# A change to a kernel

A Trainium2 kernel in raw Bass. Each change is traced through the code before it is run; then its result is given, and at the end why.

## The inputs

From the reference program:

~~~python
kernel_name = 'mk_conv_preact_d2_conv_nchw128_r2_985831'
~~~

The reference program's inputs, by name, type and shape:

~~~text
x: float32 [16, 64, 64, 64]
L0_conv_w_in: float32 [128, 64]
L0_conv_b_in: float32 [128]
L0_conv_kg_w1: float32 [128, 128]
L0_conv_kg_b1: float32 [128]
L0_conv_kg_w2: float32 [1152, 128]
L0_conv_kg_b2: float32 [1152]
L0_conv_w_out: float32 [64, 128]
L0_conv_b_out: float32 [64]
L1_conv_w_off: float32 [18, 64, 3, 3]
L1_conv_b_off: float32 [18]
L1_conv_w_mask: float32 [9, 64, 3, 3]
L1_conv_b_mask: float32 [9]
L1_conv_w_def: float32 [64, 64, 3, 3]
L1_conv_w_1x1: float32 [64, 91, 1, 1]
L1_conv_b_1x1: float32 [64]
L1_conv_bn_gamma: float32 [64]
L1_conv_bn_beta: float32 [64]
L1_conv_bn_mean: float32 [64]
L1_conv_bn_var: float32 [64]
~~~

## The kernel

This version passes the check below. Parts that the changes do not touch are left out, as marked.

~~~python
from contextlib import ExitStack
import concourse.bass as bass
from concourse import mybir
F32 = mybir.dt.float32
I32 = mybir.dt.int32
ALU = mybir.AluOpType
ACT = mybir.ActivationFunctionType
B, C, H, W = 16, 64, 64, 64
HID = 2 * C
PIX = H * W
KK = 9
CH = 512
NCH = PIX // CH
ROWS = CH // W
TILES = CH // 128
NT = PIX // 128
PW = W + 2
TR = H + 1
REC = 2 * C
OM = 41
MROW = 32
# ... lines 22 to 32 left out
    ((1, "taps 0"), (2, "taps 1"), (3, "first_offsets 2"), (5, "first_offsets 3"), (5, "convolve 2"), (6, "first_pixels 1"), (6, "exp"),
     (6, "first_offsets 4"), (7, "ln"), (7, "x_stats"), (7, "first_points 2"), (8, "tanh"), (8, "first_offsets 5"), (KK, "first_pixels 2")),
    ((1, "project"), (1, "taps 0"), (2, "taps 1"), (3, "residual"), (3, "first_offsets 6"), (4, "first_offsets 7"), (5, "first_pixels 3"),
     (5, "convolve 2"), (6, "exp"), (6, "first_points 3"), (7, "ln"), (7, "x_stats"), (8, "tanh"), (8, "finish")),
    ((1, "project"), (1, "taps 0"), (2, "taps 1"), (4, "residual"), (5, "convolve 2"), (6, "exp"), (6, "first_points 4"),
     (7, "ln"), (7, "x_stats"), (8, "tanh"), (8, "finish")),
)
PLAN_NORM = ((1, "project"), (1, "x_mean"), (3, "x_var"), (4, "residual"), (4, "group_mean"), (5, "x_norm"),
             (6, "group_var"), (6, "hidden_units"), (7, "kernel_taps"), (8, "finish"), (8, "normalise"), (KK, "kernels"))
PLAN_PREPARE = (
    ((1, "last_row"), (1, "to_table 0"), (2, "offsets 0"), (3, "to_table 1"), (3, "offsets 1"),
     (4, "to_table 2"), (5, "to_pixels 0"), (5, "to_table 3"), (6, "offsets 2"),
     (7, "offsets 3"), (8, "to_table 4"), (8, "finish"), (KK, "to_pixels 1")),
    ((1, "offsets 4"), (2, "offsets 5"), (2, "to_table 5"), (3, "to_pixels 2"), (4, "offsets 6"), (4, "to_table 6"),
     (5, "offsets 7"), (6, "to_table 7"), (7, "to_pixels 3"), (8, "finish")),
    ((1, "points 0"), (2, "points 1"), (2, "next_indices"), (3, "points 2"), (4, "hidden 0"), (5, "hidden 1"),
     (6, "hidden 2"), (7, "hidden 3"), (8, "finish")),
)
def is_first(n):
    return isinstance(n, int) and n == 0
def group(b, g, plan, sample, steps):
    done = 0
    for units, step in plan:
        if units > done:
            sample(b, g, done, units)
            done = units
        name, _, number = step.partition(" ")
        if name in steps:
            steps[name](b, g, int(number or 0))
    if done < KK:
        sample(b, g, done, KK)
GN_STEPS = 7
MEAN, VAR, POOL, UNITS, KERN = 400, 401, 402, 403, 404
MATH_STEPS = 17
IDX_STEP = 11
THROTTLE = {0: 1, 2: 2, 4: 3, 6: 4, 7: 5}
REC_SLOT = 16 * NCH // 2
LAST = (TR * PW - PIX) // 2
FIRST_ROWS = 16
# ... lines 72 to 77 stand in the diff
def build(nc, ins, out):
    table = nc.dram_tensor("patch_table", (2 * TR, PW, REC), F32).ap()
    table_rows = table.rearrange("r x d -> (r x) d")
    x = ins["x"].rearrange("b c h w -> b c (h w)")
    y = out.rearrange("b c h w -> b c (h w)")
    with ExitStack() as ctx:
        def sb(name, shape, dt=F32):
            return ctx.enter_context(nc.sbuf_tensor(name, shape, dt))
        def ps(name):
            return ctx.enter_context(nc.psum_tensor(name, [128, CH], F32))
        def sem(name):
            return ctx.enter_context(nc.semaphore(name))
        ident = sb("ident", [128, 128])
        pair2 = sb("pair2", [128, 128])
        grid = sb("grid", [128, NT, 2 * KK])
        base = sb("base", [128, B])
        w_in = sb("w_in", [128, HID])
        w_out = sb("w_out", [HID, 2 * C])
        kg_w1 = sb("kg_w1", [HID, HID])
        kg_w2 = sb("kg_w2", [HID, KK, HID])
        w_om = sb("w_om", [128, 6, OM])
        w_1x1a = sb("w_1x1a", [C, C])
        w_last = sb("w_last", [C + OM, C])
        vec = sb("vec", [128, 8])
        b_1x1 = sb("b_1x1", [C, 1])
        kg_b2 = sb("kg_b2", [HID, KK])
        w_pair = sb("w_pair", [128, PAIRS, C])
        eps_c = sb("eps_c", [128, 1])
        tanh_c = sb("tanh_c", [128, 1])
        half_c = sb("half_c", [128, 1])
        one_c = sb("one_c", [128, 1])
        half_bom = sb("half_bom", [OM, 1])
        bn_scale = sb("bn_scale", [C, 1])
        bn_shift = sb("bn_shift", [C, 1])
        bn_tmp = sb("bn_tmp", [C, 1])
        stat0 = sb("stat0", [128, NCH, 6])
# ... lines 114 to 119 left out
        xb = sb("xb", [128, 2, PIX])
        xh = sb("xh", [128, PW, PW])
        n0_z = sb("n0_z", [128, 2, CH])
        n0, zs, oc = n0_z, n0_z[0:C, 0, :], n0_z[0:C, 1, :]
# ... lines 124 to 126 left out
        uc = sb("uc", [128, 2, CH])
# ... lines 128 to 135 left out
        np1 = sb("np1", [128, PW, PW])
        np_runs = np1[:, :, :].rearrange("p r x -> p (r x)")
        rec = sb("rec", [128, 2, TILES, REC])
        rec_all = sb("rec_all", [128, 2 * REC])
        rec_l, side_idx = rec_all[0:LAST, :], rec_all[127:128, 0:128].bitcast(I32)
        omc = sb("omc", [OM, 2, CH])
        px = sb("px", [128, NT, OM])
        pt = sb("pt", [128, NT, 2 * KK])
        fl = sb("fl", [128, NT, 2 * KK])
        w0 = sb("w0", [128, NT, 2 * KK])
        ti = w0[:, :, :].bitcast(I32)
        cat = sb("cat", [128, 2, PIX])
        idx = sb("idx", [128, 2 * NCH, KK, TILES], I32)
        wgt = sb("wgt", [128, 2 * NCH, KK, TILES, 4])
        w_def = wgt[:, :, :, :, :].rearrange("p g k t d -> p (g k t d)")[0:C, 0:KK * C]
        ixu = sb("ixu", [128, 2, KK, TILES], I32)
        gat = sb("gat", [128, KK + 1, TILES * 2 * REC])
        pairs = sb("pairs", [128, PAIRS, TILES, 2 * C])
        single = sb("single", [128, TILES // 2, 2 * C])
        val = sb("val", [128, 2, CH])
        mish = [uc, gat[:, 1, :].rearrange("p (j c) -> p j c", j=2)]
        def stage(c):
            return gat[:, 2 + c // 2, c % 2 * CH:(c % 2 + 1) * CH]
# ... lines 159 to 165 left out
        rstd1 = wgt_ps[:, CH - 1:CH]
# ... lines 167 to 170 left out
        side_in = [sem(f"side_in{i}") for i in range(SIDES)]
# ... lines 172 to 174 left out
        x_in = [sem("x_in_lower"), sem("x_in_upper")]
# ... lines 176 to 183 left out
        tr_mm, rec_done, rec_dve = sem("tr_mm"), sem("rec_done"), sem("rec_dve")
        rec_out = [sem("rec_out0"), sem("rec_out1")]
# ... lines 186 to 193 left out
        zs_done, oc_done, oc_out = sem("zs_done"), sem("oc_done"), sem("oc_out")
# ... lines 195 to 198 left out
        LATE = {
            "w_out": w_out[:, :], "w_om": w_om[:, :, :], "w_def": w_def, "w_1x1a": w_1x1a[:, :], "w_cat": w_last[C:C + OM, :],
            "b_1x1": b_1x1[:, :], "grid": grid[:, :, :], "base": base[:, :],
        }
        ALL_WEIGHTS = 16 * len(WEIGHTS)
        ALL_LATE = 16 * len(LATE)
        b_in, kg_b1, b_out = vec[:, 0:1], vec[:, 1:2], vec[:, 2:3]
        b_om, gamma, beta = vec[0:OM, 3:4], vec[0:C, 4:5], vec[0:C, 5:6]
        bn_mean, bn_var = vec[0:C, 6:7], vec[0:C, 7:8]
        def span(c):
            return bass.ds(c * CH, CH)
        def steps_ps(n):
            return (tap_ps[0], tap_ps[1])[n] if isinstance(n, int) and n < 2 else tr_ps
        def hidden_ps(n, j):
            return (z_ps, tap_ps[0])[j] if isinstance(n, int) and n == 1 else (xh_ps, yo_ps)[j]
        def inner(buf, lo, hi, r0, c0):
            return buf[lo:hi, bass.ds(r0, ROWS), c0:c0 + W]
        block = ctx.enter_context(nc.Block())
        @block.sync
        def _(sp):
            sp.sem_inc(rec_out[0], 16)
            sp.sem_inc(rec_out[1], 16)
            sp.sem_inc(last_out, 16)
            sp.sem_inc(oc_out, 16)
            def load_x(n, h):
                if not is_first(n):
                    sp.wait_ge(x_in[h], n * 16)
                sp.dma_start(xb[C * h:C * h + C, n % 2, :], x[n, :, :] if isinstance(n, int) else x[bass.ds(n, 1), :, :].rearrange("o c p -> (o c) p")).then_inc(x_in[h], 16)
            def store_last(n):
# ... lines 228 to 239 stand in the diff
                else:
# ... lines 241 to 250 stand in the diff
                sp.dma_start(tile, ins[name]).then_inc(weights_in, 16)
            for name, tile in LATE.items():
                sp.dma_start(tile, ins[name]).then_inc(late_in, 16)
            load_x(0, 0)
            sp.wait_ge(cleared, 2)
            zero_runs = table_rows[TR * PW:, :].rearrange("(a p n) d -> a p (n d)", a=2, p=65)
            zeros = np_runs[0:65, 0:zero_runs.shape[2]]
            for a in range(2):
                sp.dma_start(zero_runs[a], zeros).then_inc(border_out, 16)
            for h in (1, 0):
                load_x(1, h)
            for c in range(0, NCH):
                if c == 6:
                    store_last(0)
                first_chunk(c)
            def side_rows(q, lo, hi):
                if lo == 0:
                    sp.wait_ge(summed, q * KK)
                    if q < NCH:
                        for i, (g0, groups) in enumerate(FIRST_GROUPS):
                            if g0 <= q < g0 + groups:
                                sp.wait_ge(first_math, i * MATH_STEPS + IDX_STEP)
                    elif q % NCH == 1:
                        sp.wait_ge(math, q // NCH * MATH_STEPS + IDX_STEP)
                    if q % NCH == 1:
                        sp.wait_ge(rec_out[0], q // NCH * REC_SLOT + (REC_SLOT + 16))
                        sp.wait_ge(rec_out[1], q // NCH * REC_SLOT + (REC_SLOT + 16))
                        sp.wait_ge(last_out, q // NCH * 16 + 32)
                        if q < NCH:
                            sp.wait_ge(border_out, 32)
                if lo == 0:
                    sp.dma_start(side_idx[0:1, :], idx[:, q % (2 * NCH), KK - 1, TILES - 1]).then_inc(side_row, 16)
                    sp.wait_ge(side_row, (q // 2 + 1) * 16)
                for p0 in range(lo, hi, 8):
                    _, rows = nc.values_load_multi_w_load_instructions(
                        side_idx[0:1, p0:p0 + 8], engines=[mybir.EngineType.SP], min_val=0, max_val=2 * TR * PW - 2,
                        skip_runtime_bounds_check_because="the points are clipped to the padded image, so each index is a row of the table")
                    for i, row in enumerate(rows):
                        p = p0 + i
                        sp.dma_start(gat[p:p + 1, KK, (TILES - 1) * 2 * REC:TILES * 2 * REC],
                                     table_rows[bass.ds(row, 2), :].rearrange("(o r) d -> o (r d)", o=1)).then_inc(side_in[q // 2 % SIDES], 16)
            def image(b, more, load):
                q = b * NCH
                if load:
# ... lines 295 to 326 stand in the diff
                image(b, True, True)
            image(B - 2, True, False)
            image(B - 1, False, False)
            sp.wait_ge(oc_out, 16 * (B * NCH + 1))
            sp.wait_ge(rec_out[0], B * REC_SLOT + 16)
            sp.wait_ge(rec_out[1], B * REC_SLOT + 16)
            sp.wait_ge(last_out, 16 * (B + 1))
            sp.wait_ge(border_out, 32)
        @block.gpsimd
        def _(pool):
            pool.memset(xh[:, :, :], 0.0).then_inc(cleared, 1)
            pool.memset(np1[:, :, :], 0.0).then_inc(cleared, 1)
            pool.wait_ge(border_out, 32)
            def image(b):
                pool.wait_ge(rec_out[0], b * REC_SLOT + (REC_SLOT + 16))
                pool.wait_ge(rec_out[1], b * REC_SLOT + (REC_SLOT + 16))
                pool.wait_ge(last_out, b * 16 + 32)
                for two in range(0, NCH // 2):
                    for i in range(2):
                        q = b * NCH + two * 2 + i
                        pool.wait_ge(ixu_done, q + 1)
                        for k in range(KK):
                            if k in THROTTLE:
                                pool.wait_ge(tap_mm, q * GROUPS + THROTTLE[k])
                            last = i == 1 and k == KK - 1
                            for t in range(TILES - 1 if last else TILES):
                                pool.indirect_dma_start(gat[:, KK if last else k, t * 2 * REC:(t + 1) * 2 * REC], None, table_rows,
                                                        bass.IndirectOffsetOnAxis(ixu[:, i, k, t:t + 1], 0)).then_inc(gathered[k], 16)
            for b in range(0, B):
                image(b)
        @block.tensor
        def _(pe):
            pe.sem_inc(xh_mm, 2)
            pe.sem_inc(yo_mm, 2)
            pe.sem_inc(tr_mm, 2)
            pe.sem_inc(px_mm, 2)
            pe.sem_inc(tap_mm, GROUPS)
            pe.sem_inc(z_mm, 2)
# ... lines 365 to 384 left out
            def banks_free(n):
                pe.wait_ge(x1_done, n * NCH + 1)
                pe.wait_ge(rec_done, n * NCH + 1)
# ... lines 388 to 422 left out
            def last_row(n):
                pe.wait_ge(np_done, n * 2 + 2)
                for t in range(2):
                    m = pe.transpose(xh_ps[0:LAST, (t + 1) * REC:(t + 2) * REC], np_runs[:, PIX + t * LAST:PIX + (t + 1) * LAST], ident[:, :])
                m.then_inc(last_mm, 1)
            def to_table(n, c, kernels_of=None):
# ... lines 429 to 433 left out
                pe.wait_ge(rec_done, q + 1)
                for t in range(TILES):
                    m = pe.transpose(tr_ps[:, t * 128:(t + 1) * 128], np_runs[:, c * CH + t * 128:c * CH + (t + 1) * 128], ident[:, :])
                m.then_inc(tr_mm, 1)
            def first_table(c):
# ... lines 439 to 446 left out
                else:
                    pe.wait_ge(rec_done, ACT_COPIES[c - 2] + REC0)
                bank = (tr_ps, z_ps)[c % 2]
                for t in range(TILES):
                    m = pe.transpose(bank[:, t * 128:(t + 1) * 128], np_runs[:, c * CH + t * 128:c * CH + (t + 1) * 128], ident[:, :])
# ... lines 452 to 457 left out
            def offsets(n, c, j, lo=0, hi=6):
                for i in range(lo, hi):
                    m = pe.matmul((om_ps, yo_ps)[j][0:OM, :], w_om[:, i, :], inner(np1, 0, 128, c * ROWS + 2 * (i // 3), i % 3),
# ... lines 461 to 463 left out
            def to_pixels(n, s):
                pe.wait_ge(om_done, n * NCH + s * 2 + 2)
                for t in range(2 * TILES):
                    m = pe.transpose(xh_ps[:, t * OM:(t + 1) * OM], omc[:, t // TILES, t % TILES * 128:(t % TILES + 1) * 128], ident[0:OM, 0:OM])
                m.then_inc(px_mm, 2)
            def first_pixels(n, c):
# ... lines 470 to 473 left out
                for t in range(TILES):
                    m = pe.transpose(xh_ps[:, t * OM:(t + 1) * OM], omc[:, c % 2, t * 128:(t + 1) * 128], ident[0:OM, 0:OM])
                m.then_inc(px_mm, 1)
            def transposes(q, p):
                pe.wait_ge(summed, q * KK + (KK + min(2 * p + 2, KK)))
                for t in range(TILES if p < PAIRS else TILES // 2):
                    m = pe.transpose(tap_ps[p % 2][:, t * 128:(t + 1) * 128], pairs[:, p, t, :] if p < PAIRS else single[:, t, :], ident[:, :])
                m.then_inc(tap_mm, 1)
            def product(b, g, p):
# ... lines 483 to 486 left out
                else:
                    pe.matmul(z_ps[0:C, :], w_last[:, :], cat[0:C + OM, b % 2, span(g)], start=False, stop=True).then_inc(z_mm, 1)
            def sample(b, g, lo=0, hi=KK):
                q = b * NCH + g
                for k in range(lo, hi):
# ... lines 492 to 500 left out
            warm_up(CH, 3)
# ... lines 502 to 544 left out
            pe.wait_ge(rec_done, ACT_COPIES[NCH - 1] + REC0)
# ... lines 546 to 549 left out
            def image(b, more, further):
                steps = {"taps": lambda b, g, i: taps(b + 1, g, i), "project": lambda b, g, i: project(b + 1, g - 1),
                         "group_mean": lambda b, g, i: group_mean(b + 1), "group_var": lambda b, g, i: group_var(b + 1),
                         "last_row": lambda b, g, i: last_row(b + 1), "to_table": lambda b, g, i: to_table(b + 1, i, b + 2 if further else None),
                         "offsets": lambda b, g, i: offsets(b + 1, i, i % 2), "to_pixels": lambda b, g, i: to_pixels(b + 1, i)} if more else {}
# ... lines 555 to 575 left out
            for b in range(0, B - 2):
                image(b, True, True)
            image(B - 2, True, False)
            image(B - 1, False, False)
        @block.scalar
        def _(act):
            act.sem_inc(xh_done, 2)
            act.sem_inc(px_done, 1)
            act.sem_inc(tap_done, 2)
            act.sem_inc(zs_done, 1)
            act.sem_inc(rec_done, REC0)
            act.sem_inc(om_act, 2)
# ... lines 588 to 605 left out
                                   ACT.Identity, bias=b_in).then_inc(xh_done, 1)
            def exp(n, s, buf=0):
                u = mish[buf]
                for j in range(2):
                    act.wait_ge(clip, n * NCH + s * 2 + (j + 1))
                    act.activation(u[:, j, :], u[:, j, :], ACT.Exp).then_inc(exp_done, 1)
            def ln(n, s, buf=0):
                u = mish[buf]
                for j in range(2):
                    act.wait_ge(exp_done, n * NCH + s * 2 + (j + 1))
                    act.activation(u[:, j, :], u[:, j, :], ACT.Ln, bias=one_c[:, :]).then_inc(ln_done, 1)
            def tanh(n, s, buf=0):
                u = mish[buf]
                for j in range(2):
                    act.wait_ge(ln_done, n * NCH + s * 2 + (j + 1))
                    act.activation(u[:, j, :], u[:, j, :], ACT.Tanh).then_inc(tanh_done, 1)
            def group_var(n):
                act.wait_ge(gn_pe, n * 2 + 2)
                act.activation(std1[:, :], xh_ps[:, 1:2], ACT.Sqrt, bias=eps_c[:, :]).then_inc(gn_act, 1)
            def normalise(n):
                act.wait_ge(gn_dve, n * GN_STEPS + 6)
                for r0, r1, done in ((0, FIRST_ROWS, np_first), (FIRST_ROWS, H, np_done)) if n == 0 else ((0, H, np_done),):
                    act.activation(np1[C:, r0:r1, 1:1 + W], xb[C:, n % 2, r0 * W:r1 * W].rearrange("p (r w) -> p r w", w=W),
                                   ACT.Identity, bias=nmean1[C:, :], scale=rinv1[C:, :]).then_inc(done, 1)
            def last_row(n):
                act.wait_ge(last_mm, n + 1)
                act.wait_ge(last_out, n * 16 + 16)
                act.activation(rec_l[:, :], xh_ps[0:LAST, REC:3 * REC], ACT.Copy).then_inc(last_rec, 1)
            def to_table(n, c):
# ... lines 635 to 640 stand in the diff
            def offsets(n, c, j):
                q = n * NCH + c
                bank = om_ps if j == 0 and (n > 0 or c == 0) else yo_ps
                act.wait_ge(om_mm, q + 1)
                if j == 0 and q > 0:
                    act.wait_ge(cat_done, q)
                act.activation(omc[0:MROW, j, :], bank[0:MROW, :], ACT.Identity, bias=b_om[0:MROW, :])
                act.activation(omc[MROW:OM, j, :], bank[MROW:OM, :], ACT.Tanh, bias=half_bom[MROW:OM, :], scale=0.5).then_inc(om_act, 1)
                act.wait_ge(om_act, q + 3)
                act.activation(omc[MROW:OM, j, :], omc[MROW:OM, j, :], ACT.Identity, bias=half_c[MROW:OM, :], scale=0.5).then_inc(om_done, 1)
            def to_pixels(n, s):
                q0 = n * NCH + s * 2
                act.wait_ge(px_mm, q0 + 4)
                act.activation(px[:, bass.ds(s * (2 * TILES), 2 * TILES), :],
                               xh_ps[:, 0:2 * TILES * OM].rearrange("p (t o) -> p t o", o=OM), ACT.Copy).then_inc(px_done, 2)
                act.activation(cat[C:C + OM, n % 2, bass.ds(s * (2 * CH), 2 * CH)], omc[:, :, :].rearrange("p j c -> p (j c)"), ACT.Copy).then_inc(cat_done, 2)
            def first_pixels(n, c):
                q = n * NCH + c
                act.wait_ge(px_mm, q + 3)
                act.activation(px[:, c * TILES:(c + 1) * TILES, :], xh_ps[:, 0:TILES * OM].rearrange("p (t o) -> p t o", o=OM), ACT.Copy).then_inc(px_done, 1)
                act.wait_ge(om_done, q + 1)
                act.activation(cat[C:C + OM, n % 2, span(c)], omc[:, c % 2, :], ACT.Copy).then_inc(cat_done, 1)
            def indices(q):
                act.activation(ixu[:, bass.ds(q % 2, 1), :, :].rearrange("p o k t -> p (o k t)"),
                               idx[:, bass.ds(q % (2 * NCH), 1), :, :].rearrange("p o k t -> p (o k t)"), ACT.Copy).then_inc(ixu_done, 1)
            def first_index(i):
                act.wait_ge(first_math, i * MATH_STEPS + IDX_STEP)
                indices(FIRST_GROUPS[i][0])
# ... lines 669 to 676 stand in the diff
                            act.wait_ge(first_math, i * MATH_STEPS + IDX_STEP)
                    indices(q + 1)
                for k in range(lo, hi):
                    if k % 2 == 0 and k > 0:
                        p = k // 2 - 1
                        act.wait_ge(tap_mm, q * GROUPS + (GROUPS + p + 1))
                        act.activation(val[:, p % 2, :], tap_ps[p % 2][:, :], ACT.Copy).then_inc(tap_done, 1)
                    if k == KK - 1:
                        act.wait_ge(tap_mm, q * GROUPS + 2 * GROUPS)
                        for h in range(2):
                            act.activation(cat[0:C, b % 2, span(g)].rearrange("p (t h x) -> p t h x", h=2, x=128)[:, :, h, :],
                                           tap_ps[PAIRS % 2][C * h:C * h + C, 0:CH // 2].rearrange("p (t x) -> p t x", x=128), ACT.Copy).then_inc(tap_done, 1)
                if hi < KK:
                    return
                act.wait_ge(z_mm, q * GROUPS + (GROUPS + 2))
                act.activation(zs[:, :], z_ps[0:C, :], ACT.Silu, bias=bn_shift[:, :], scale=bn_scale[:, :]).then_inc(zs_done, 1)
            def sample_end(b, g, lo, hi):
                sample(b, g, lo, hi, False)
            x_var(0)
            act.wait_ge(cleared, 2)
            hidden(0, 0)
            x_norm(0)
            hidden(0, 1)
            hidden_units(0)
            for s in range(2, NCH // 2):
                hidden(0, s)
            for s in range(NCH // 2):
                exp(0, s, s % 2)
                ln(0, s, s % 2)
# ... lines 706 to 724 left out
            offsets(0, 1, 1)
            first_pixels(0, 1)
            first_index(1)
            def image(b, more, further):
                steps = {"exp": lambda b, g, i: exp(b + 1, g), "ln": lambda b, g, i: ln(b + 1, g), "tanh": lambda b, g, i: tanh(b + 1, g),
                         "group_var": lambda b, g, i: group_var(b + 1), "normalise": lambda b, g, i: normalise(b + 1),
                         "last_row": lambda b, g, i: last_row(b + 1), "to_table": lambda b, g, i: to_table(b + 1, i),
                         "next_indices": lambda b, g, i: next_indices(b + 1),
                         "offsets": lambda b, g, i: offsets(b + 1, i, i % 2), "to_pixels": lambda b, g, i: to_pixels(b + 1, i)} if more else {}
                if b == 0:
                    steps["first_offsets"] = lambda b, g, i: offsets(0, i, i % 2)
                    steps["first_pixels"] = lambda b, g, i: to_pixels(0, i)
                if further:
                    steps["hidden"] = lambda b, g, i: hidden(b + 2, i)
                    steps["x_var"] = lambda b, g, i: x_var(b + 2)
                    steps["x_norm"] = lambda b, g, i: x_norm(b + 2)
                    steps["hidden_units"] = lambda b, g, i: hidden_units(b + 2)
                if b == 0:
                    for g in range(0, 3):
                        group(b, g, PLAN_START[g], sample, steps)
                else:
                    group(b, 0, PLAN_FIRST, sample, steps)
                    for g in range(1, 3):
                        group(b, g, PLAN_BLOCK0, sample, steps)
                group(b, 3, PLAN_BLOCK0, sample, steps)
                group(b, 4, PLAN_NORM, sample, steps)
                for i in range(3):
                    group(b, 5 + i, PLAN_PREPARE[i], (sample, sample, sample_end)[i], steps)
            for b in range(0, B - 2):
# ... lines 754 to 759 stand in the diff
            dve.sem_inc(oc_done, 1)
            dve.sem_inc(conv, 1)
            dve.sem_inc(n0_done, 1)
            dve.sem_inc(summed, KK)
            dve.memset(eps_c[:, :], EPS).then_inc(consts_set, 1)
            dve.memset(half_c[:, :], 0.5).then_inc(consts_set, 1)
            dve.memset(one_c[:, :], 1.0).then_inc(consts_set, 1)
            def hidden(n, s):
                for j in range(2):
                    q = n * NCH + s * 2 + j
                    dve.wait_ge(xh_mm, q + 1)
                    dve.tensor_scalar(n0[C:, j, :], xb[C:, n % 2, span(s * 2 + j)], mr0[C:, 0:1], mr0[C:, 1:2],
                                      ALU.subtract, ALU.mult).then_inc(n0_done, 1)
            def x_stats(n, s):
                if n == 0 and s == 0:
                    dve.wait_ge(x_first, 16)
                elif s == (2 if n == 0 else 0):
                    dve.wait_ge(x_in[1], n * 16 + 16)
                for j in range(2):
                    dve.bn_stats(stat0[C:, bass.ds(s * 2 + j, 1), :].rearrange("p o s -> p (o s)"), xb[C:, n % 2, span(s * 2 + j)]).then_inc(x_stat_done, 1)
            def x_mean(n):
                dve.wait_ge(x_stat_done, n * NCH + NCH)
                dve.bn_aggr(aggr0[C:, :], stat0[C:, :, :].rearrange("p c s -> p (c s)")).then_inc(kernel_dve, 1)
            def x_var(n):
                done = n * KERNEL_STEPS
                dve.wait_ge(kernel_pe, n * 5 + 1)
                dve.tensor_copy(mr0[C:, 0:1], steps_ps(n)[C:, MEAN:MEAN + 1]).then_inc(kernel_dve, 1)
                dve.tensor_tensor(dev0[C:, :], aggr0[C:, 0:1], steps_ps(n)[C:, MEAN:MEAN + 1], ALU.subtract).then_inc(kernel_dve, 1)
                dve.wait_ge(kernel_dve, done + 3)
                dve.scalar_tensor_tensor(sq0[C:, :], dev0[C:, :], dev0[C:, :], aggr0[C:, 1:2], ALU.mult, ALU.add).then_inc(kernel_dve, 1)
            def x_norm(n):
# ... lines 791 to 794 left out
                dve.tensor_tensor(dev0[C:, :], dev0[C:, :], mr0[C:, 1:2], ALU.mult).then_inc(kernel_dve, 1)
            def kernels(n):
                done = n * KERNEL_STEPS
                dve.wait_ge(kernel_pe, n * 5 + 5)
                dve.tensor_tensor(kb[:, :], steps_ps(n)[:, KERN:KERN + KK], kg_b2[:, :], ALU.add).then_inc(kernel_dve, 1)
                dve.wait_ge(kernel_dve, done + 7)
                for k in range(PE_TAPS):
                    dve.tensor_scalar(diag[:, k, :], ident[:, :], kb[:, k:k + 1], None, ALU.mult).then_inc(kernel_dve, 1)
            def convolve(n, s, row, buf=0):
                q0 = n * NCH + s * 2
                for k in range(3 * row, 3 * row + 3):
                    for j in range(2):
# ... lines 807 to 812 left out
                        dve.scalar_tensor_tensor(acc, src, kb[:, k:k + 1], acc, ALU.mult, ALU.add).then_inc(conv, 1)
                if row < 2:
# ... lines 815 to 820 left out
            def project(n, s, buf=0):
                for j in range(2):
                    dve.wait_ge(tanh_done, n * NCH + s * 2 + (j + 1))
                    dve.tensor_tensor(mish[buf][:, j, :], mish[buf][:, j, :], conv_ps[buf][j][:, :], ALU.mult).then_inc(mished, 1)
            def residual(n, s):
                if s == 0:
                    dve.wait_ge(x_in[0], n * 16 + 16)
                for j in range(2):
                    q = n * NCH + s * 2 + j
                    own = xb[:, n % 2, span(s * 2 + j)]
                    dve.wait_ge(yo_mm, q + 3)
                    dve.scalar_tensor_tensor(own, (xh_ps, yo_ps)[j][:, :], b_out, own, ALU.add, ALU.add).then_inc(x1_done, 1)
                    dve.wait_ge(x1_done, q + 2)
                    dve.bn_stats(stat1[:, bass.ds(s * 2 + j, 1), :].rearrange("p o s -> p (o s)"), own).then_inc(st_done, 1)
# ... lines 835 to 837 left out
            def group_var(n):
# ... lines 839 to 842 left out
                dve.scalar_tensor_tensor(sq1[:, :], dev1[:, :], dev1[:, :], aggr1[:, 1:2], ALU.mult, ALU.add).then_inc(gn_dve, 1)
            def normalise(n):
                dve.wait_ge(gn_act, n + 1)
                dve.reciprocal(rinv1[:, :], std1[:, :]).then_inc(gn_dve, 1)
                dve.wait_ge(gn_dve, n * GN_STEPS + 5)
                dve.scalar_tensor_tensor(nmean1[:, :], gmean1[:, :], -1.0, rinv1[:, :], ALU.mult, ALU.mult).then_inc(gn_dve, 1)
                dve.tensor_copy(rstd1, rinv1[:, :]).then_inc(gn_dve, 1)
                dve.wait_ge(gn_dve, n * GN_STEPS + 7)
                for r0, r1, done in ((0, FIRST_ROWS, np_first), (FIRST_ROWS, H, np_done)) if n == 0 else ((0, H, np_done),):
                    dve.scalar_tensor_tensor(np1[0:C, 1 + r0:1 + r1, 1:1 + W],
                                             xb[0:C, n % 2, r0 * W:r1 * W].rearrange("p (r w) -> p r w", w=W), gmean1[0:C, :],
                                             rstd1[0:C, :].unsqueeze(2).to_broadcast([C, r1 - r0, W]), ALU.subtract, ALU.mult).then_inc(done, 1)
            def first_table(c):
                dve.wait_ge(tr_mm, c + 3)
                dve.tensor_copy(stage(c), (tr_ps, z_ps)[c % 2][:, :]).then_inc(rec_dve, 1)
            def points_of(n, part, counter, before, g0, groups):
                def then(i, inst):
                    inst.then_inc(counter, 1)
                    dve.wait_ge(counter, before + i)
                slots = bass.ds((n % 2) * NCH + g0, groups)
                tiles = bass.ds(g0 * TILES, groups * TILES)
                if part == 0:
                    dve.wait_ge(px_done, n * NCH + (g0 + groups + 1))
                    then(1, dve.tensor_tensor(pt[:, tiles, :], px[:, tiles, 0:2 * KK], grid[:, tiles, :], ALU.add))
                    then(2, dve.tensor_scalar(pt[:, tiles, :], pt[:, tiles, :], -1.0, float(H), ALU.max, ALU.min))
                    then(3, dve.tensor_copy(ti[:, tiles, :], pt[:, tiles, :]))
                    then(4, dve.tensor_copy(fl[:, tiles, :], ti[:, tiles, :]))
                    then(5, dve.tensor_tensor(w0[:, tiles, :], fl[:, tiles, :], pt[:, tiles, :], ALU.is_gt))
                    then(6, dve.tensor_tensor(fl[:, tiles, :], fl[:, tiles, :], w0[:, tiles, :], ALU.subtract))
                if part == 1:
                    then(7, dve.tensor_scalar(fl[:, tiles, :], fl[:, tiles, :], float(H - 1), None, ALU.min))
                    then(8, dve.tensor_tensor(pt[:, tiles, :], pt[:, tiles, :], fl[:, tiles, :], ALU.subtract))
                    then(9, dve.tensor_scalar(w0[:, tiles, :], pt[:, tiles, :], -1.0, 1.0, ALU.mult, ALU.add))
                    then(10, dve.scalar_tensor_tensor(fl[:, tiles, 0:KK], fl[:, tiles, 0:KK], float(PW), fl[:, tiles, KK:2 * KK], ALU.mult, ALU.add))
                    then(11, dve.tensor_scalar(idx[:, slots, :, :].rearrange("p g k t -> p g t k"),
                                               fl[:, tiles, 0:KK].rearrange("p (g t) k -> p g t k", g=groups),
                                               base[:, bass.ds(n, 1)], None, ALU.add))
                if part == 2:
                    then(12, dve.tensor_tensor(w0[:, tiles, 0:KK], w0[:, tiles, 0:KK], px[:, tiles, MROW:OM], ALU.mult))
                    then(13, dve.tensor_tensor(pt[:, tiles, 0:KK], pt[:, tiles, 0:KK], px[:, tiles, MROW:OM], ALU.mult))
                    wx, wy = (w0, pt), (w0, pt)
                    for d in range(4):
                        then(14 + d, dve.tensor_tensor(
                            wgt[:, slots, :, :, d].rearrange("p g k t -> p g t k"),
                            wx[d // 2][:, tiles, KK:2 * KK].rearrange("p (g t) k -> p g t k", g=groups),
                            wy[d % 2][:, tiles, 0:KK].rearrange("p (g t) k -> p g t k", g=groups), ALU.mult))
            def points(n, part):
                points_of(n, part, math, n * MATH_STEPS, 0, NCH)
            def first_points(i):
                g0, groups = FIRST_GROUPS[i]
                for part in range(3):
                    points_of(0, part, first_math, i * MATH_STEPS, g0, groups)
            def slot(q, k):
                return KK if k == KK - 1 and q % 2 == 1 else k
            def add_corners(q, k):
                p, half = k // 2, k % 2
                total = pairs[:, p, :, half * C:half * C + C] if p < PAIRS else single[:, :, :].rearrange("p t (h c) -> p (t h) c", h=2)
                dve.wait_ge(scaled, q * KK + (k + 1))
                dve.tensor_reduce(total, gat[:, slot(q, k), :].rearrange("p (t d c) -> p t c d", t=TILES, d=4),
                                  mybir.AxisListType.X, ALU.add).then_inc(summed, 1)
            def sample(b, g, lo=0, hi=KK):
                q = b * NCH + g
                if lo == 0:
                    if g == 0:
                        dve.wait_ge(math, b * MATH_STEPS + MATH_STEPS)
                    dve.tensor_copy(wgt_ps[:, 0:KK * TILES * 4], wgt[:, bass.ds(q % (2 * NCH), 1), :, :, :].rearrange("p o k t d -> p (o k t d)")).then_inc(wgt_done, 1)
                    dve.wait_ge(wgt_done, q + 1)
                for k in range(lo, hi):
                    patch = gat[:, slot(q, k), :].rearrange("p (n c) -> p n c", c=C)
                    wk = wgt_ps[:, k * TILES * 4:(k + 1) * TILES * 4]
                    if k == KK - 1 and q % 2 == 1:
                        dve.wait_ge(side_in[q // 2 % SIDES], q // 2 // SIDES * SIDE_ROWS + SIDE_ROWS)
                    dve.wait_ge(gathered[k], q * (16 * TILES) + 16 * TILES - (16 * ((q + 1) // 2) if k == KK - 1 else 0))
                    dve.tensor_tensor(patch, patch, wk.unsqueeze(2).to_broadcast([128, TILES * 4, C]), ALU.mult).then_inc(scaled, 1)
                    if k > 0:
# ... lines 918 to 920 left out
            def finish(b, g):
                q = b * NCH + g
                dve.wait_ge(zs_done, q + 2)
                dve.wait_ge(oc_out, q * 16 + 16)
                dve.tensor_tensor(oc[:, :], zs[:, :], xb[0:C, b % 2, span(g)], ALU.add).then_inc(oc_done, 1)
# ... lines 926 to 944 left out
            def then(inst):
                step[0] += 1
                inst.then_inc(chain, 1)
                dve.wait_ge(chain, step[0])
            dve.wait_ge(late_in, ALL_LATE)
            dve.wait_ge(set_pe, 1)
            then(dve.tensor_copy(w_pair[:, :, :].rearrange("p k c -> p (k c)"), tap_ps[0][:, 0:PAIRS * C]))
            then(dve.tensor_copy(w_last[0:C, :], tap_ps[0][0:C, PAIRS * C:GROUPS * C]))
            dve.sem_inc(set_dve, 1)
            dve.wait_ge(set_act, 1)
            then(dve.reciprocal(bn_scale[:, :], bn_tmp[:, :]))
            then(dve.tensor_tensor(bn_scale[:, :], bn_scale[:, :], gamma, ALU.mult))
            then(dve.tensor_tensor(bn_shift[:, :], b_1x1[:, :], bn_mean, ALU.subtract))
            then(dve.tensor_tensor(bn_shift[:, :], bn_shift[:, :], bn_scale[:, :], ALU.mult))
            then(dve.tensor_tensor(bn_shift[:, :], bn_shift[:, :], beta, ALU.add))
            then(dve.tensor_scalar(half_bom[:, :], b_om, 0.5, None, ALU.mult))
            dve.sem_inc(set_dve, 1)
# ... lines 962 to 975 left out
            dve.sem_inc(math, MATH_STEPS)
            def image(b, more, further):
                steps = {"convolve": lambda b, g, i: convolve(b + 1, g, i),
# ... lines 979 to 981 left out
                         "points": lambda b, g, i: points(b + 1, i)} if more else {}
# ... lines 983 to 1004 left out
            for b in range(0, B - 2):
                image(b, True, True)
            image(B - 2, True, False)
            image(B - 1, False, False)
def kernel(**inputs):
# ... lines 1010 to 1024 left out
    arrays["base"] = np.tile((np.arange(B) % 2 * (TR * PW) + PW + 1).astype(np.float32), (128, 1))
# ... lines 1026 to 1031 left out
    w_om = np.zeros((2, C, 2, 3, OM), np.float32)
    for ky in range(3):
        w_om[ky % 2, :, ky // 2, :, 0:KK] = w_off[0::2, :, ky, :].transpose(1, 2, 0)
        w_om[ky % 2, :, ky // 2, :, KK:2 * KK] = w_off[1::2, :, ky, :].transpose(1, 2, 0)
        w_om[ky % 2, :, ky // 2, :, MROW:OM] = w_mask[:, :, ky, :].transpose(1, 2, 0)
    arrays["w_om"] = w_om.reshape(128, 6, OM)
# ... lines 1038 to 1040 left out
    w_cat = np.zeros((OM, C), np.float32)
    w_cat[0:KK] = w_1x1[:, C:C + 2 * KK:2].T
    w_cat[KK:2 * KK] = w_1x1[:, C + 1:C + 2 * KK:2].T
    w_cat[MROW:OM] = w_1x1[:, C + 2 * KK:].T
# ... lines 1045 to 1051 left out
    vec[MROW:OM, 3] = get("L1_conv_b_mask")
# ... lines 1053 to 1059 left out
    out = nc.dram_tensor("out_0", (B, C, H, W), F32, kind="ExternalOutput").ap()
# ... lines 1061 to 1063 left out
~~~

## The check

Each version is built for the chip and then run in the instruction-level simulator with its race detector on. The run must end, and the outputs must be finite and agree with the reference within bounds. A version can fail by a data race, a semaphore race, a deadlock, NaN or inf, wrong values, a read of memory that it has not written, or a refusal by the build. The simulator fills memory that was never written with NaN and refuses most reads of bytes that still belong to an earlier tile.

## Change 1, to the kernel above

~~~diff
--- before.py
+++ after.py
@@ -72,6 +72,7 @@
 FIRST_GROUPS = ((0, 1), (1, 1), (2, 2), (4, 2), (6, 2))
 SIDES = 8
 SIDE_ROWS = 16 * 128
+SIDE_CUT = (80, 88, 104, 112, 128)
 BY_DVE = (1, 3, 5)
 REC0 = 1 + len(BY_DVE)
 ACT_COPIES = tuple(sum(c not in BY_DVE for c in range(n + 1)) for n in range(NCH))
@@ -228,12 +229,6 @@
                 sp.wait_ge(last_rec, n + 1)
                 dst = table_rows[bass.ds((n % 2) * (TR * PW) + PIX, 2 * LAST), :].rearrange("(t p) d -> p t d", p=LAST)
                 sp.dma_start(dst, rec_l[:, :].rearrange("p (t d) -> p t d", t=2)).then_inc(last_out, 16)
-            def store_chunks(n, s):
-                for j in range(2):
-                    c = s * 2 + j
-                    sp.wait_ge(rec_done, n * NCH + s * 2 + (j + 2))
-                    dst = table_rows[bass.ds((n % 2) * (TR * PW) + c * CH, CH), :].rearrange("(t p) d -> p t d", p=128)
-                    sp.dma_start(dst, rec[:, j, :, :]).then_inc(rec_out[j], 16)
             def first_chunk(c):
                 if c in BY_DVE:
                     sp.wait_ge(rec_dve, BY_DVE.index(c) + 1)
@@ -241,10 +236,6 @@
                     sp.wait_ge(rec_done, ACT_COPIES[c] + REC0)
                 dst = table_rows[c * CH:(c + 1) * CH, :].rearrange("(t p) d -> p t d", p=128)
                 sp.dma_start(dst, stage(c).rearrange("p (t d) -> p t d", t=TILES)).then_inc(rec_out[c % 2], 16)
-            def store_out(b, g):
-                sp.wait_ge(oc_done, b * NCH + g + 2)
-                dst = y[b, :, span(g)] if isinstance(b, int) else y[bass.ds(b, 1), :, span(g)].rearrange("o c p -> (o c) p")
-                sp.dma_start(dst, oc[:, :]).then_inc(oc_out, 16)
             sp.dma_start(xb[C:, 0, 0:PIX // 2], x[0, :, 0:PIX // 2]).then_inc(x_first, 16)
             sp.dma_start(xb[C:, 0, PIX // 2:], x[0, :, PIX // 2:]).then_inc(x_in[1], 16)
             for name, tile in WEIGHTS.items():
@@ -295,32 +286,12 @@
                     sp.wait_ge(np_done, b * 2 + 2)
                     load_x(b + 2, 1)
                 side_rows(q + 1, 0, 128)
-                store_out(b, 0)
-                side_rows(q + 3, 0, 72)
-                store_out(b, 1)
-                side_rows(q + 3, 72, 128)
-                store_out(b, 2)
-                side_rows(q + 5, 0, 72)
-                store_out(b, 3)
-                side_rows(q + 5, 72, 104)
+                side_rows(q + 3, 0, 128)
+                side_rows(q + 5, 0, 80)
                 if more:
                     store_last(b + 1)
-                    store_chunks(b + 1, 0)
-                side_rows(q + 5, 104, 128)
-                if more:
-                    store_chunks(b + 1, 1)
-                store_out(b, 4)
-                side_rows(q + 7, 0, 16)
-                if more:
-                    store_chunks(b + 1, 2)
-                side_rows(q + 7, 16, 32)
-                if more:
-                    store_chunks(b + 1, 3)
-                side_rows(q + 7, 32, 64)
-                store_out(b, 5)
-                side_rows(q + 7, 64, 128)
-                store_out(b, 6)
-                store_out(b, NCH - 1)
+                side_rows(q + 5, 80, 128)
+                side_rows(q + 7, 0, 128)
                 if load:
                     load_x(b + 2, 0)
             for b in range(0, B - 2):
@@ -635,6 +606,9 @@
                 act.wait_ge(tr_mm, n * NCH + (c + 3))
                 act.wait_ge(rec_out[c % 2], (n * (NCH // 2) + c // 2) * 16 + 16)
                 act.activation(rec[:, c % 2, :, :].rearrange("p t d -> p (t d)"), tr_ps[:, :], ACT.Copy).then_inc(rec_done, 1)
+                act.wait_ge(rec_done, n * NCH + (c + 2))
+                dst = table_rows[bass.ds((n % 2) * (TR * PW) + c * CH, CH), :].rearrange("(t p) d -> p t d", p=128)
+                act.dma_start(dst, rec[:, c % 2, :, :]).then_inc(rec_out[c % 2], 16)
             def first_table(c):
                 act.wait_ge(tr_mm, c + 3)
                 act.activation(stage(c), (tr_ps, z_ps)[c % 2][:, :], ACT.Copy).then_inc(rec_done, 1)
@@ -669,8 +643,13 @@
             def next_indices(n):
                 act.wait_ge(math, n * MATH_STEPS + IDX_STEP)
                 indices(n * NCH)
+            def store_out(q):
+                act.wait_ge(oc_done, q + 2)
+                act.dma_start(y[q // NCH, :, span(q % NCH)], oc[:, :]).then_inc(oc_out, 16)
             def sample(b, g, lo=0, hi=KK, within=True):
                 q = b * NCH + g
+                if lo == 0 and q > 1:
+                    store_out(q - 2)
                 if within and lo == 0 and q > 0:
                     for i, (g0, _) in enumerate(FIRST_GROUPS):
                         if q + 1 == g0:
@@ -754,6 +733,8 @@
                 image(b, True, True)
             image(B - 2, True, False)
             image(B - 1, False, False)
+            store_out(B * NCH - 2)
+            store_out(B * NCH - 1)
         @block.vector
         def _(dve):
             dve.sem_inc(x1_done, 1)
~~~

### Trace

1. Hunks, in diff order.
 - Constants: `SIDE_CUT` is added, and no printed line uses it.
 - SP: `store_chunks` is removed (`rec_done` wait, `rec` to table, `rec_out`).
 - SP: `store_out` is removed (`oc_done` wait, `oc` to `y`, `oc_out`).
 - SP `image`: all eight `store_out` and four `store_chunks` calls go, and the `side_rows` cuts become 0-128, 0-128, 0-80, 80-128, 0-128. `load_x(b + 2, 0)` now follows `side_rows(q + 7, 0, 128)` directly.
 - ACT `to_table`: a wait on `rec_done` and a DMA of `rec[:, c % 2]` to the table are added.
 - ACT `sample`: `store_out(q - 2)` is added at the start of each group with q > 1.
 - ACT tail: stores of chunks 126 and 127 are added.

2. `SIDE_CUT` is a dead constant. It touches no memory.

3. Does the moved chunk store read `rec` too early? `rec_done` starts at `REC0` = 4. The first table adds ACT's copies: 8 chunks less the 3 in `BY_DVE` leaves 5, giving 9. For n=1, c=0 the activation makes it 10, and the new wait is 1*8 + 0 + 2 = 10. For c=7 it is 17 on both sides. For n=15, c=7 the wait is 129, and the count is 9 + 15*8 = 129. The DMA starts only after its own activation has completed.

4. Is `rec` rewritten under the store? The activation in front has `act.wait_ge(rec_out[c % 2], (n * (NCH // 2) + c // 2) * 16 + 16)`. For n=1, c=2 that is 96: 16 initial, 64 from four first chunks, 16 from the c=0 store. Each store of `rec` on a parity is awaited in full before the next, so two of these stores never share the count in flight. Issue from ACT is legal, since the Trainium skill puts plain copies on SP or ACT.

5. Do gathers of the next image still wait for the table? Pool waits for `rec_out[0]` at b*64 + 80. For b=1 that is 144 = 16 + 64 + 64, which needs all four even stores of n=1. `side_rows` has the same wait for q % NCH == 1. The counts are unchanged by the move.

6. Can ACT's stores form a cycle with DVE? `store_out(q-2)` waits for `oc_done` >= q. With 1 initial, that is met by `finish` of chunk q-2. That finish waits for `zs_done` >= q, set by ACT's Silu of chunk q-2 (1 initial plus q-1), and for `oc_out` >= (q-2)*16 + 16, which needs the store of chunk q-3. ACT issues that store at the start of sample q-1. Both ACT actions precede the wait in ACT's program.
 For q=2: `oc_done` must be 2, from `finish` of chunk 0, which needs `zs_done` 2 and the initial `oc_out` 16. For q=64: chunk 62 needs the store of chunk 61, issued at sample 63. The plans put `finish` at unit 8, and its binding to a chunk is in left-out lines. The printed waits show no cycle.

7. Is `oc` overwritten during its store? `finish(q)` waits for `oc_out` >= q*16 + 16, the full count of the store of q-1. That closes the WAR on `oc`. The final SP wait is 16*(128+1) = 2064, and all 128 stores plus the initial 16 reach it: samples 2..127 issue chunks 0..125, the tail issues 126 and 127.

8. Which ordering went with the removed SP waits? The old SP program had `store_out(b, NCH - 1)` immediately before `load_x(b + 2, 0)`. Its wait was `sp.wait_ge(oc_done, b * NCH + g + 2)`: for b=0, g=7 it is 9, so `finish(0, 7)` had completed.
 `finish` reads `xb[0:C, b % 2, span(g)]`. `load_x(b + 2, 0)` writes `xb[0:C, (b+2) % 2, :]`. For b=0 both are partitions 0-63 of slot 0, all 4096 columns. So the removed wait guarded the same bytes.

9. Does a remaining wait cover that? Before `load_x(2, 0)` SP performs these in image 0, besides the waits of `load_x(2, 1)` and of the earlier `side_rows` calls:
 - `np_done` >= 2, at the start of image 0: covers the normalise only.
 - `side_rows(7, 0, 128)`: `summed` >= 63. `summed` starts at 9 and gains 9 per group, so 63 means groups 0 to 5 are summed.
 - `side_row` >= (7//2+1)*16 = 64: the completion of SP's own index DMA.
 - inside `load_x`, `x_in[0]` >= 32: the loads of images 0 and 1.
 - `store_last(1)`'s `last_rec` wait: the last-row work on ACT.
 None of them, those earlier waits included, is an increment made after `finish(0, 6)` or `finish(0, 7)`.

10. Could `summed` imply those finishes indirectly? `finish(0, 7)` waits for `zs_done` >= 9, the Silu of chunk 7, which comes after group 7's taps. `finish(0, 6)` needs `zs_done` >= 8, after group 6's taps. With `summed` = 63 only groups 0-5 are known to be summed. These finishes therefore lie strictly later than everything SP waits on. The 128 row DMAs of `side_rows(7)` are not awaited by SP; they only raise `side_in`, and DVE waits on that.

11. How wide is the window? SP needs to issue 128 row DMAs and their register loads, while DVE must still process groups 6 and 7, each with nine gathers of four indirect DMAs. The load may thus start well before `finish(0, 7)`. It would also put image 2 into the residual of image 0's last chunks. For a middle image, b=6, the limit is `summed` >= 55*9 = 495, again groups through 53, while chunks 54 and 55 still need `xb` slot 0. The last loading image, b=13, repeats this in slot 1.

12. Upper half: `load_x(b + 2, 1)` keeps its `np_done` wait, and `finish` reads only partitions 0-63. `side_rows` itself keeps all its waits, and `side_idx` is partition 127 while `rec_l` spans 0-96. No further fault stands there.

13. Weighing: the semaphore counts of the moved stores hold, and the new ACT DMAs wait on their producers. The certain loss is the `oc_done` wait in front of `load_x(b + 2, 0)`, first at b=0, where the DMA write to `xb[0:C, 0, :]` and the DVE read in `finish(0, 6)` or `finish(0, 7)` have no order. Wrong values would follow from the same place, but the race detector should meet the unordered pair first. The forecast is a data race on `xb`.

Verdict before the run: it fails with a data race (chance of passing: 4 in 100).

### Result

The version failed with a data race.

~~~text
RaceCondition: Single-core race (core 0)
WRITE(xb) without proper synchronization with prior op READ(xb) which is DVE instruction #443, but this WRITE is only synchronized with DVE instructions through #426. The current op is SDMA packets on HWDGE queue of SP (qSPDynamicHW) engines 0,1,2,3,4,5,6,7,8,9,10,11,12,13,14,15 (#549 on engine 0).
Prior Instruction I-87149 : DVE TensorTensor wait:S[oc_out]>=96 out=[dt.float32@n0_z_set+512:[[1024, 64], [1, 512]]] in=[dt.float32@n0_z_set:[[1024, 64], [1, 512]], dt.float32@xb_set+2560:[[8192, 64], [1, 512]]] op=AluOpType.add  update:S[oc_done]++1
Current Instruction I-3773 :  SP DMACopy wait:S[x_in_lower]>=32 out=[dt.float32@xb_set:[[8192, 64], [1, 4096]]] in=[dt.float32@in_x_set+524288:[[4096, 64], [1, 4096]]] queue=qSPDynamicHW mode=Copy oob_is_err=True cce_op=AluOpType.bypass single_packet=False ant_dge_precooked=False  update:S[x_in_lower]+=16
~~~

## Trying a fix

Step 9 found it. DVE #443 waits `oc_out` >= 96, so it is `finish(0, 5)` reading `xb` from 2560; the write waiting `x_in_lower` >= 32 is `load_x(2, 0)`, ordered only through DVE #426. A repair can supply `oc_done` >= q + 9, covering all eight finishes, directly before that load.

~~~diff
--- before.py
+++ after.py
@@ -294,4 +294,5 @@
                 side_rows(q + 7, 0, 128)
                 if load:
+                    sp.wait_ge(oc_done, q + NCH + 1)
                     load_x(b + 2, 0)
             for b in range(0, B - 2):
~~~

For b=0 the wait is 9: 1 initial plus eight finishes, so every lower-half read of the slot precedes the load. The new risk is a cycle: `finish(0, 7)` needs the store of chunk 6, which ACT issues at the start of sample 8, and that needs nothing SP issues after the load. The old SP program waited for the same count there. What remains is a second race in the moved stores that the first one hid. Chance of passing: 88 in 100.

The patched version passed the check.

The run confirms that the load now follows all eight finishes, and its end confirms the forecast that the added wait closes no cycle, though the patched version was not run on a chip. The forecast's "needs nothing SP issues after the load" rested partly on left-out lines. The patch cures the fault and keeps both moved stores on ACT. It gives up starting the load beside the image's last finishes. Issuing the load from ACT after the last store's wait might be another place; that was not run, and whether it closes a cycle with the residual that needs the load rests on left-out lines.

## Why change 1 failed

The rule, from the code and the Trainium skill's architecture page, is that engines are ordered only by semaphores, and unsynchronised access to one memory is a real hazard. Before the change, `store_out(b, NCH - 1)` stood just before the load on SP, and its wait protected the slot as a side effect. A chip could add image 2's data to image 0; how often is not run.

The trace in hindsight. The forecast of a data race on `xb` was right. Steps 8 and 9 decided it.

Step 9's list leaves out the `first_math` wait of 4*17 + 11 = 79 in `side_rows(7, 0, 128)`; the printed plan has `first_points 4` among the first steps, so it changes nothing. Step 13 is too narrow in "the DVE read in `finish(0, 6)` or `finish(0, 7)`": chunk 5 is open too, since its finish needs `zs_done` 7, a count reached after the sums that SP waits for. Step 11's "each with nine gathers of four indirect DMAs" is false for group 7: its last tap has `TILES - 1` = 3, so it has 35 rather than 36.

Step 6 rested partly on left-out lines binding `finish` to a chunk. The failing run stopped too early to settle its cycle question. The patched version keeps the stores on ACT, differs from the failing one by a single added wait and ends, so the moved stores close no cycle there.

To carry over. When instructions move from one queue to another, list each wait that left with them and check which later instruction on the old queue touches bytes those waits guarded, including the earliest access still open.
